# A change to a kernel

A Trainium2 kernel in raw Bass. Each change is traced through the code before it is run; then its result is given, and at the end why.

## The inputs

The reference program's inputs, by name, type and shape:

~~~text
x: float32 [16, 512, 128]
adj: int32 [16, 512, 512]
L0_gnn_W: float32 [128, 128]
L0_gnn_a: float32 [1, 256]
L1_gnn_W: float32 [128, 128]
L1_gnn_a: float32 [256, 1]
L2_gnn_W_w: float32 [128, 128]
L2_gnn_W_b: float32 [128]
L2_gnn_ai_w: float32 [1, 128]
L2_gnn_ai_b: float32 [1]
L2_gnn_aj_w: float32 [1, 128]
L2_gnn_aj_b: float32 [1]
L3_gnn_adj: float32 [1]
L3_gnn_weight: float32 [4, 128, 128]
L3_gnn_bias: float32 [128]
~~~

## The kernel

This version passes the check below. Parts that the changes do not touch are left out, as marked.

~~~python
from contextlib import ExitStack
import concourse.bass as bass
from concourse import mybir
F32 = mybir.dt.float32
BF16 = mybir.dt.bfloat16
I32 = mybir.dt.int32
ALU = mybir.AluOpType
ACT = mybir.ActivationFunctionType
AX = mybir.AxisListType
P = 128
G = 16
N = 512
D = 128
C = N // P
REL = 4
EPS = 1e-5
SLOPE = 0.2
FLOOR = 1e-30
TINY = 1e-37
LAYERS = 3
S1, S2 = 129, 130
FIRST, ALL_STEPS = -4, 2 + G * (LAYERS + 1)
LAST_ATTENTION, ATTENTION_END = G * LAYERS - 4, G * LAYERS + 3
R_EIGHTY, EXPONENT, BIAS, Z, RZ = range(5)
class Item:
    def __init__(self, l, g, r):
        self.l, self.g, self.r, self.b, self.m = l, g, r % 4, r % 2, g % 8
        self.done = g + (G * l + 1)
        self.of_layer = g + 1
def item(n):
    return Item(n // G, n % G, n % G) if n >= 0 else None
def build(nc, x, adj, adj_rows, w_in, w_out, a_in, b2, ab2, w3, b3, out):
    ctx = ExitStack()
    with ctx:
        def sb(name, shape, dt=F32):
            return ctx.enter_context(nc.sbuf_tensor(name, shape, dt))
        def pb(name, shape, dt=F32):
            return ctx.enter_context(nc.psum_tensor(name, shape, dt))
        sems = {}
        def sem(name):
            if name not in sems:
                sems[name] = ctx.enter_context(nc.semaphore(name))
            return sems[name]
        X = sb("X", [P, G, C, D])
        MT = sb("MT", [P, G, C, N], BF16)
# ... lines 46 to 49 left out
        empty_col = sb("empty_col", [P, G, C])
        x_cur = sb("x_cur", [P, C, D])
        xT = sb("xT", [P, 2, N])
        x_sum = sb("x_sum", [P, 2])
        hx = sb("hx", [P, 4, C, 132])
        h_mean = sb("h_mean", [P, 8, D])
        h_scaled = sb("h_scaled", [P, 2, C, 132])
        smax_own = sb("smax_own", [P, 2])
        smax = sb("smax", [P, 2])
        shifts = sb("shifts", [P, 2, 3])
        factors_raw = sb("factors_raw", [P, 2, 3, C])
        factors = sb("factors", [P, 2, 3, C])
        q_rows = sb("q_rows", [P, N])
        edge = sb("edge", [P, C, N])
        PT = sb("PT", [P, 2, C, N])
        col_tmp = sb("col_tmp", [P, 2, 5, C])
        col_full = sb("col_full", [P, G, C])
        residual = sb("residual", [P, 2, C, D])
        lin = residual
        mean_term = sb("mean_term", [P, 2, C, D])
        z_row = sb("z_row", [P, 2, C])
        rz_row = sb("rz_row", [P, 2, C])
        y = sb("y", [P, 2, C, D])
        elu_exp = sb("elu_exp", [P, C, D])
        stats = sb("stats", [P, C, 6])
        mean_var = sb("mean_var", [P, 2, C, 2])
        var_eps = sb("var_eps", [P, 2, C])
        rstd = sb("rstd", [P, 2, C])
# ... lines 78 to 84 left out
        col_sum = sb("col_sum", [P, 2, C])
# ... lines 86 to 95 left out
        bias2_hi = sb("bias2_hi", [P, 130], BF16)
        bias2_mid = sb("bias2_mid", [P, 130], BF16)
        bias2_rest = sb("bias2_rest", [P, 130])
        bias2_parts = sb("bias2_parts", [P, 130], BF16)
        rank_one = sb("rank_one", [P, 2, P], BF16)
        bias2_col = sb("bias2_col", [P, 1])
        bias3 = sb("bias3", [P, D])
        ab2_sb = sb("ab2_sb", [P, 2])
        shift_k = sb("shift_k", [P, 5])
        b2_a = sb("b2_a", [P, 2])
        floor_col = sb("floor_col", [P, 1])
        minus_full = sb("minus_full", [P, G, C])
        flag_int = sb("flag_int", [P, 1], I32)
        xT_ps = pb("xT_ps", [P, N])
        h_ps = pb("h_ps", [P, 2, 512])
        rows_ps = pb("rows_ps", [P, N])
        o_ps = [pb(f"o_ps{b}", [P, C, 256]) for b in range(2)]
        h_all_ps = h_ps[:, :, 0:260].rearrange("p k (c w) -> p k c w", c=2)
        smax_ps, h_mean_ps = h_ps[:, 0, 260:260 + P], h_ps[:, 1, 260:260 + D]
        def h_chunk_ps(c, width):
            return h_ps[:, c // 2, (c % 2) * 130:(c % 2) * 130 + width]
        sums_ps = (xT_ps, rows_ps)
        block = ctx.enter_context(nc.Block())
        def halves_of(chunks):
            return chunks.rearrange("p (k c) w -> p k c w", k=2)
        def pipeline(slot, begin, end, items):
            for n in range(begin, end):
                slot(lambda k, n=n: item(n + k) if n + k < items else None, n)
        def last_layers(attention_slot, relation_slot):
            def slot(at, n):
                if n < ATTENTION_END:
                    attention_slot(lambda k: at(k) if at(k) and at(k).l < LAYERS else None, n)
                relation_slot(lambda k: at(k) if at(k) and at(k).l == LAYERS else None, n)
            return slot
        def halves(it):
            return it.of_layer + (G if it.l == 2 else 0)
        def settle(eng):
            eng.wait_ge(sem("ready"), 1)
        def not_binary(eng):
            eng.wait_ge(sem("flag"), 1)
            return eng.value_load(flag_int[0:1, 0:1], min_val=0, max_val=1) > 0
        @block.sync
        def _(sp):
            def load_x(it):
                sp.dma_start(X[:, it.g, :, :], x[it.g, :, :, :]).then_inc(sem(f"x_in{it.g}"), 16)
# ... lines 141 to 156 left out
        W_IN, B_IN = 16 * 3, 16 * 3
        @block.gpsimd
        def _(pool):
# ... lines 160 to 167 left out
            def load_mask(it):
                pool.dma_start(MT[:, it.g, :, :], adj[it.g, :, :, :]).then_inc(sem(f"mask_in{it.g}"), 16)
            def mean(it):
                if it.l == 2:
                    if it.g >= 2:
                        pool.wait_ge(sem("y_lin"), it.of_layer - 2)
                elif it.g >= 2:
                    pool.wait_ge(sem("residual"), it.done - 2)
                pool.wait_ge(sem("h_mean"), halves(it))
                if it.l == 0:
                    pool.wait_ge(sem("empty_row"), it.of_layer)
                pool.tensor_tensor(mean_term[:, it.b, :, :],
                                   h_mean[:, it.m, :].unsqueeze(1).broadcast_to([P, C, D]),
                                   empty_row[:, it.g, :].unsqueeze(2).broadcast_to([P, C, D]),
                                   ALU.mult).then_inc(sem("mean_raw"), 1)
            def add_residual(it):
                if it.g >= 2:
                    pool.wait_ge(sem("y_sum"), it.done - 2)
                pool.wait_ge(sem(f"x_in{it.g}"), 16)
                pool.wait_ge(sem("mean_raw"), it.done)
                pool.tensor_tensor(residual[:, it.b, :, :], X[:, it.g, :, :], mean_term[:, it.b, :, :],
                                   ALU.add).then_inc(sem("residual"), 1)
            def scale_h(it):
                if it.l == 1:
                    pool.wait_ge(sem("rz_col"), it.of_layer)
                    by, first = col_tmp[:, it.b, RZ, :], 1
                else:
                    pool.wait_ge(sem("factors"), halves(it))
                    by, first = factors[:, it.b, 2, :], 0
                if it.l > 0 or it.g >= 2:
                    pool.wait_ge(sem("att"), it.done - 2)
                pool.tensor_tensor(h_scaled[:, it.b, :, first:1 + D], hx[:, it.r, :, first:1 + D],
                                   by.unsqueeze(2).broadcast_to([P, C, 1 + D - first]),
                                   ALU.mult).then_inc(sem("h_scaled"), 1)
            def find_rstd(it):
                pool.wait_ge(sem("mean_var"), it.done)
                pool.tensor_tensor(var_eps[:, it.b, :], mean_var[:, it.b, :, 1], eps_tile[:], ALU.add)\
                    .then_inc(sem("var_eps"), 1)
                pool.wait_ge(sem("var_eps"), it.done)
                pool.tensor_tensor(rstd[:, it.b, :], var_eps[:, it.b, :], neg_half[:], ALU.pow)\
                    .then_inc(sem("rstd"), 1)
            def find_offset(it):
                pool.tensor_tensor(neg_mean[:, it.b, :], mean_var[:, it.b, :, 0], minus_one[:], ALU.mult)\
                    .then_inc(sem("neg_mean"), 1)
                pool.wait_ge(sem("rstd"), it.done)
                pool.wait_ge(sem("neg_mean"), it.done)
                pool.tensor_tensor(offset[:, it.b, :], neg_mean[:, it.b, :], rstd[:, it.b, :], ALU.mult)\
                    .then_inc(sem("offset"), 1)
            def elu_low(it):
                pool.wait_ge(sem("elu_exp"), it.done - G)
                pool.tensor_tensor(elu_exp[:, :, :], elu_exp[:, :, :], X[:, it.g, :, :], ALU.add)\
                    .then_inc(sem("elu_low"), 1)
            def attention_slot(at, n):
                if at(8) and at(8).l == 0:
                    load_mask(at(8))
                if at(1) and at(1).l != 1:
                    scale_h(at(1))
                if at(-1) and at(-1).l == 1:
                    elu_low(at(-1))
                if at(-1) and at(-1).l == 0:
                    mean(at(-1))
                    add_residual(at(-1))
                if at(1) and at(1).l == 2:
                    mean(at(1))
                if at(-1) and at(-1).l == 2:
                    elu_low(at(-1))
                if at(-2):
                    find_rstd(at(-2))
                    find_offset(at(-2))
                if at(1) and at(1).l == 1:
                    scale_h(at(1))
            def relation_slot(at, n):
                if at(1):
                    it = at(1)
                    pool.wait_ge(sem("y_sum"), it.done - 2)
                    pool.wait_ge(sem("x_new"), it.done - G)
                    pool.tensor_tensor(residual[:, it.b, :, :], X[:, it.g, :, :],
                                       bias3[:, :].unsqueeze(1).broadcast_to([P, C, D]),
                                       ALU.add).then_inc(sem("residual"), 1)
                if at(-1):
                    find_rstd(at(-1))
                    find_offset(at(-1))
            def redo():
                with pool.Fori(0, G) as g:
                    for l in range(LAYERS):
# ... lines 253 to 265 left out
                        else:
                            pool.wait_ge(sem("re_terms"), k)
                            pool.tensor_tensor(h_scaled[:, 0, :, 0:1 + D], hx[:, 0, :, 0:1 + D],
                                               factors[:, 0, 2, :].unsqueeze(2).broadcast_to([P, C, 1 + D]),
                                               ALU.mult).then_inc(sem("re_scaled"), 1)
                            pool.wait_ge(sem("re_empty"), k_outer)
                            pool.tensor_tensor(mean_term[:, 0, :, :],
                                               h_mean[:, 0, :].unsqueeze(1).broadcast_to([P, C, D]),
                                               empty_row[:, 0, :].unsqueeze(2).broadcast_to([P, C, D]),
                                               ALU.mult).then_inc(sem("re_mean"), 1)
                        if l > 0:
                            settle(pool)
# ... lines 278 to 284 left out
                    pool.tensor_tensor(residual[:, 0, :, :], X[:, g, :, :],
                                       bias3[:, :].unsqueeze(1).broadcast_to([P, C, D]),
                                       ALU.add).then_inc(sem("re_residual"), 1)
                    redo_offset(g * (LAYERS + 1) + (LAYERS + 1))
            def redo_offset(k):
# ... lines 290 to 310 left out
        def _(pe):
# ... lines 312 to 318 left out
            def transpose_x(rows):
                for c in range(C):
                    last = pe.transpose(xT_ps[:, c * P:(c + 1) * P], rows[:, c, :], ident[:])
                return last
            def next_transpose(it):
                if it.l > 0 or it.g >= 1:
                    pe.wait_ge(sem("xT"), it.done - 1)
                if it.l == 0:
                    pe.wait_ge(sem(f"x_in{it.g}"), 16)
                else:
                    pe.wait_ge(sem("x_new"), it.done - G)
                transpose_x(X[:, it.g, :, :]).then_inc(sem("xT_ps"), 1)
# ... lines 331 to 344 left out
            def project(it):
                pe.wait_ge(sem("xT"), it.done)
                if it.l > 0 or it.g >= 1:
                    pe.wait_ge(sem("hx"), it.done - 1)
                    pe.wait_ge(sem("smax"), it.done - 1)
                if it.l == 2 and it.g == 0:
                    pe.wait_ge(sem("bias2_parts"), 1)
                last = project_layer(it.l, it.b)
                last.then_inc(sem("h_ps"), 1)
            def spread_max(it):
                pe.wait_ge(sem("smax_own"), it.done)
                pe.transpose(smax_ps, smax_own[:, it.b:it.b + 1].broadcast_to([P, P]), ident[:])\
                    .then_inc(sem("smax_ps"), 1)
            def spread_rows(it):
                if it.l == 1:
                    pe.wait_ge(sem("hx"), it.done)
                else:
                    pe.wait_ge(sem("factors"), halves(it))
                last = item(it.done - 2)
                if last and last.l == 1:
                    pe.wait_ge(sem("edge_lin"), last.of_layer * C)
                elif last:
                    pe.wait_ge(sem("PT"), last.done * C)
                for c in range(C):
                    col = hx[:, it.r, c, S1:S1 + 1] if it.l == 1 else factors[:, it.b, 0, c:c + 1]
                    last = pe.transpose(rows_ps[:, c * P:(c + 1) * P], col.broadcast_to([P, P]), ident[:])
                last.then_inc(sem("rows_ps"), 1)
            def attend(it):
                pe.wait_ge(sem("PT"), it.done * C)
                pe.wait_ge(sem("h_scaled"), it.done)
                if it.done > 2 and item(it.done - 3).l == 0:
                    pe.wait_ge(sem("y_sum"), it.done - 2)
                first = 1 if it.l == 1 else 0
                for ic in range(C):
                    for jc in range(C):
                        last = pe.matmul(o_ps[it.b][:, ic, first:1 + D], PT[:, it.b, jc, ic * P:(ic + 1) * P],
                                         h_scaled[:, it.b, jc, first:1 + D], start=(jc == 0), stop=(jc == C - 1))
                last.then_inc(sem("att"), 1)
            def attention_slot(at, n):
                if at(1):
                    spread_rows(at(1))
                if at(2):
                    spread_max(at(2))
                if n == G + 2:
                    pe.wait_ge(sem("flag_own"), 1)
                    pe.wait_ge(sem("xT"), at(3).done)
                    pe.transpose(xT_ps[:, 0:P], flag_own[:, 0:1].broadcast_to([P, P]), ident[:])\
                        .then_inc(sem("flag_ps"), 1)
                    pe.wait_ge(sem("flag_max"), 1)
                if at(4):
                    next_transpose(at(4))
                if at(3):
                    project(at(3))
                if n == -1:
                    pe.wait_ge(sem("b_in"), B_IN)
                    pe.matmul(o_ps[1][:, 0, 0:2], bias2_col[:, 0:1].broadcast_to([P, P]), a_cols[:, 2, :],
                              start=True, stop=True).then_inc(sem("b2_ps"), 1)
                if at(0):
                    attend(at(0))
            def gather(it):
                pe.wait_ge(sem("split"), it.of_layer)
                if it.g == 0:
                    pe.wait_ge(sem("xT"), G * LAYERS)
                elif it.g == 1:
                    pe.wait_ge(sem("PT"), G * LAYERS * C)
                else:
                    pe.wait_ge(sem("sum_taken"), it.of_layer - 2)
                for jc in range(C):
                    for part in range(3):
# ... lines 414 to 416 left out
            def project_sum(it):
                pe.wait_ge(sem("sum_taken"), it.of_layer)
                if it.g < 2:
                    pe.wait_ge(sem("y_lin"), G - 1 + it.g)
                else:
                    pe.wait_ge(sem("y_sum"), it.done - 2)
                for c in range(C):
                    last = pe.matmul(o_ps[it.b][:, c, 1:1 + D], xT[:, it.b, c * P:(c + 1) * P], w_rel[:, 0, :],
                                     start=True, stop=True)
                last.then_inc(sem("att"), 1)
            def relation_slot(at, n):
                if at(1):
                    gather(at(1))
                if at(0):
                    project_sum(at(0))
# ... lines 432 to 481 left out
        def _(act):
# ... lines 483 to 493 left out
            def take_xT(it):
                act.wait_ge(sem("xT_ps"), it.done)
                if it.l > 0 or it.g >= 2:
                    act.wait_ge(sem("h_ps"), it.done - 2)
                extra = dict(accum_out=x_sum[:, it.b:it.b + 1]) if it.l in (0, 2) else {}
                act.activation(xT[:, it.b, :], xT_ps[:], ACT.Copy, **extra).then_inc(sem("xT"), 1)
            def take_h(it):
                act.wait_ge(sem("h_ps"), it.done)
                if it.l in (0, 2):
                    if it.l > 0 or it.g >= 8:
                        act.wait_ge(sem("mean_raw"), halves(it) - 8)
                    act.activation(h_mean[:, it.m, :], h_mean_ps, ACT.Copy,
                                   scale=1.0 / N).then_inc(sem("h_mean"), 1)
                act.copy(halves_of(hx[:, it.r, :, 1:131]), h_all_ps).then_inc(sem("hx"), 1)
            def node_factors(it):
                act.wait_ge(sem("smax"), it.done)
                act.activation(shifts[:, it.b, :], shift_k[:, 0:3], ACT.Copy, scale=smax[:, it.b:it.b + 1])\
                    .then_inc(sem("shifts"), 1)
                act.wait_ge(sem("shifts"), it.done)
                if it.l > 0 or it.g >= 2:
                    act.wait_ge(sem("PT"), (it.done - 2) * C)
                    act.wait_ge(sem("h_scaled"), it.done - 2)
                raw = factors_raw[:, it.b, :, :]
                act.activation(raw[:, 0, :], hx[:, it.r, :, S1], ACT.Relu, scale=1 - SLOPE,
                               bias=shifts[:, it.b, 0:1])
                act.activation(raw[:, 1, :], hx[:, it.r, :, S2], ACT.Exp, scale=1 - SLOPE,
                               bias=shifts[:, it.b, 1:2])
                act.activation(raw[:, 2, :], hx[:, it.r, :, S2], ACT.Exp, scale=SLOPE,
                               bias=shifts[:, it.b, 2:3]).then_inc(sem("factors_raw"), 1)
                act.wait_ge(sem("factors_raw"), halves(it))
                act.activation(factors[:, it.b, 0, :], raw[:, 0, :], ACT.Exp, scale=-1.0)
                act.activation(factors[:, it.b, 1:3, :], raw[:, 1:3, :], ACT.Identity, bias=floor_col[:, 0:1])\
                    .then_inc(sem("factors"), 1)
            def column_exponents(it):
                act.wait_ge(sem("smax"), it.done)
                act.activation(shifts[:, it.b, 0:2], shift_k[:, 3:5], ACT.Copy, scale=smax[:, it.b:it.b + 1])\
                    .then_inc(sem("shifts"), 1)
                act.wait_ge(sem("shifts"), it.done)
                act.activation(col_tmp[:, it.b, EXPONENT, :], hx[:, it.r, :, S2], ACT.Relu, scale=1 - SLOPE,
                               bias=shifts[:, it.b, 0:1]).then_inc(sem("exponent"), 1)
            def take_rows(it):
                act.wait_ge(sem("rows_ps"), it.done)
                if it.g >= 1:
                    act.wait_ge(sem("edge_lin"), (it.of_layer - 1) * C)
                act.activation(q_rows[:, :], rows_ps[:], ACT.Copy, scale=SLOPE).then_inc(sem("rows_taken"), 1)
            def edges(it, cs):
                if cs[0] == 0:
                    act.wait_ge(sem("col_bias"), it.of_layer)
                for c in cs:
                    act.wait_ge(sem("edge_lin"), it.g * C + (c + 1))
                    act.activation(edge[:, c, :], edge[:, c, :], ACT.Exp, bias=col_tmp[:, it.b, BIAS, c:c + 1],
                                   scale=col_full[:, it.g, c:c + 1]).then_inc(sem("edge"), 1)
            def elu(it):
                if it.l > 1 or it.g >= 1:
                    act.wait_ge(sem("elu_exp"), it.done - (G + 1))
                if it.l == 1:
                    act.wait_ge(sem("att"), it.done)
                    lin_ps = o_ps[it.b][:, :, 1:1 + D]
                    act.activation(elu_low_arg[:, :, :], lin_ps, ACT.Relu, scale=-1.0)\
                        .then_inc(sem("elu_low_arg"), 1)
                else:
                    act.wait_ge(sem("y_lin"), it.of_layer)
                    act.activation(elu_low_arg[:, :, :], lin[:, it.b, :, :], ACT.Relu, scale=-1.0)\
                        .then_inc(sem("elu_low_arg"), 1)
                if it.done > G + 1:
                    act.wait_ge(sem("y_sum"), it.done - 1)
                act.wait_ge(sem("elu_low_arg"), it.done - G)
                act.activation(elu_exp[:, :, :], elu_low_arg[:, :, :], ACT.Exp, scale=-1.0)\
                    .then_inc(sem("elu_exp"), 1)
            def normalize(b, g, offset_sem, done, name):
                act.wait_ge(offset_sem, done)
                for c in range(C):
                    last = act.activation(X[:, g, c, :], y[:, b, c, :], ACT.Identity, bias=offset[:, b, c:c + 1],
                                          scale=rstd[:, b, c:c + 1])
                last.then_inc(sem(name), 1)
            def take_norm(it):
                normalize(it.b, it.g, sem("offset"), it.done, "x_new")
            def flag(it):
                act.wait_ge(sem(f"mask_in{it.g}"), 16)
                if it.g >= 1:
                    act.wait_ge(sem("flag_sum"), it.of_layer - 1)
                act.activation(square_out[:, :], MT[:, it.g, :, :].rearrange("p c i -> p (c i)"), ACT.Square,
                               bias=minus_half[:, 0:1], accum_out=flag_sum[:, it.g, :])\
                    .then_inc(sem("flag_sum"), 1)
            def attention_slot(at, n):
                if at(1) and at(1).l == 1:
                    take_rows(at(1))
                if at(-1) and at(-1).l == 1:
                    elu(at(-1))
                if at(1) and at(1).l == 1:
                    edges(at(1), (0, 1))
                if at(2) and at(2).l in (0, 2):
                    node_factors(at(2))
                if at(2) and at(2).l == 1:
                    column_exponents(at(2))
                if at(-1) and at(-1).l == 2:
                    elu(at(-1))
                if at(1) and at(1).l == 1:
                    edges(at(1), (2, 3))
                if at(-3) and at(-3).l != 1:
                    take_norm(at(-3))
                if at(-2) and at(-2).l == 1:
                    take_norm(at(-2))
                if at(3):
                    take_h(at(3))
                if at(4):
                    take_xT(at(4))
                if n == -1:
                    act.wait_ge(sem("b2_ps"), 1)
                    act.copy(b2_a[:, :], o_ps[1][:, 0, 0:2]).then_inc(sem("b2_a"), 1)
                if at(0) and at(0).l == 0:
                    flag(at(0))
            def relation_slot(at, n):
                if at(3):
                    it = at(3)
                    act.wait_ge(sem("split_rest"), it.of_layer)
                    act.copy(split[:, it.r, 1, :, :], rest[:, it.b, :, :]).then_inc(sem("split_mid"), 1)
                if at(4):
                    it = at(4)
                    act.wait_ge(sem("x_new"), it.done - G)
                    if it.g >= 4:
                        act.wait_ge(sem("sums"), it.of_layer - 4)
                    act.copy(split[:, it.r, 0, :, :], X[:, it.g, :, :]).then_inc(sem("split_hi"), 1)
                if at(1):
                    it = at(1)
                    act.wait_ge(sem("sums"), it.of_layer)
                    if it.g >= 2:
                        act.wait_ge(sem("att"), it.done - 2)
# ... lines 622 to 627 left out
            def redo():
                with act.Fori(0, G) as g:
                    for l in range(LAYERS):
# ... lines 631 to 635 left out
                        if l != 1:
                            act.activation(h_mean[:, 0, :], h_mean_ps, ACT.Copy,
                                           scale=1.0 / N).then_inc(sem("re_h_mean"), 1)
                        act.copy(halves_of(hx[:, 0, :, 1:131]), h_all_ps).then_inc(sem("re_hx"), 1)
                        act.wait_ge(sem("re_smax"), k)
                        k0 = 3 if l == 1 else 0
                        act.activation(shifts[:, 0, 0:3 if l != 1 else 2], shift_k[:, k0:5 if l == 1 else 3], ACT.Copy,
                                       scale=smax[:, 0:1]).then_inc(sem("re_shifts"), 1)
                        act.wait_ge(sem("re_shifts"), k)
                        if l == 1:
                            act.activation(col_tmp[:, 0, EXPONENT, :], hx[:, 0, :, S2], ACT.Relu, scale=1 - SLOPE,
                                           bias=shifts[:, 0, 0:1]).then_inc(sem("re_terms"), 1)
                            act.wait_ge(sem("re_rows"), k)
                            act.activation(q_rows[:, :], rows_ps[:], ACT.Copy, scale=SLOPE)\
                                .then_inc(sem("re_rows_taken"), 1)
                            for c in range(C):
                                act.wait_ge(sem("re_edge_lin"), g * C + (c + 1))
                                act.activation(edge[:, c, :], edge[:, c, :], ACT.Exp, bias=col_tmp[:, 0, BIAS, c:c + 1],
                                               scale=col_full[:, 0, c:c + 1]).then_inc(sem("re_edge"), 1)
                        else:
                            raw = factors_raw[:, 0, :, :]
# ... lines 657 to 660 left out
                            act.activation(raw[:, 2, :], hx[:, 0, :, S2], ACT.Exp, scale=SLOPE,
                                           bias=shifts[:, 0, 2:3]).then_inc(sem("re_raw"), 1)
                            act.wait_ge(sem("re_raw"), g * 2 + (1 if l == 0 else 2))
                            act.activation(factors[:, 0, 0, :], raw[:, 0, :], ACT.Exp, scale=-1.0)
                            act.activation(factors[:, 0, 1:3, :], raw[:, 1:3, :], ACT.Identity, bias=floor_col[:, 0:1])\
                                .then_inc(sem("re_terms"), 1)
                        if l > 0:
# ... lines 668 to 670 left out
                            else:
                                act.wait_ge(sem("re_lin"), g * 2 + 2)
                                high = lin[:, 0, :, :]
                            act.activation(elu_low_arg[:, :, :], high, ACT.Relu, scale=-1.0).then_inc(sem("re_elu_arg"), 1)
                            act.wait_ge(sem("re_elu_arg"), g * 2 + l)
                            act.activation(elu_exp[:, :, :], elu_low_arg[:, :, :], ACT.Exp, scale=-1.0)\
# ... lines 677 to 688 left out
            def redo_norm(g, k):
                settle(act)
                act.wait_ge(sem("re_offset"), k)
                for c in range(C):
                    last = act.activation(X[:, g, c, :], y[:, 0, c, :], ACT.Identity, bias=offset[:, 0, c:c + 1],
                                          scale=rstd[:, 0, c:c + 1])
                last.then_inc(sem("re_x"), 1)
# ... lines 696 to 701 left out
        def _(dve):
# ... lines 703 to 708 left out
            for f, value in enumerate((1 - SLOPE, SLOPE - 1, -SLOPE, 1 - SLOPE, SLOPE)):
                dve.memset(shift_k[:, f:f + 1], value)
            dve.memset(hx[:, :, :, 0:1], 1.0).then_inc(sem("ones"), 1)
            def split_bias2():
                dve.wait_ge(sem("b2_a"), 1)
                dve.tensor_tensor(bias2[:, D:D + 2], b2_a[:, :], ab2_sb[:, :], ALU.add).then_inc(sem("bias2"), 1)
                dve.wait_ge(sem("bias2"), 1)
                dve.tensor_copy(bias2_hi[:, :], bias2[:, :]).then_inc(sem("bias2"), 1)
                dve.wait_ge(sem("bias2"), 2)
                dve.tensor_copy(bias2_parts[0:1, :], bias2_hi[0:1, :])
                dve.tensor_tensor(bias2_rest[:, :], bias2[:, :], bias2_hi[:, :], ALU.subtract)\
                    .then_inc(sem("bias2"), 1)
                dve.wait_ge(sem("bias2"), 3)
                dve.tensor_copy(bias2_mid[:, :], bias2_rest[:, :]).then_inc(sem("bias2"), 1)
                dve.wait_ge(sem("bias2"), 4)
                dve.tensor_copy(bias2_parts[32:33, :], bias2_mid[32:33, :])
                dve.tensor_tensor(bias2_parts[64:65, :], bias2_rest[64:65, :], bias2_mid[64:65, :], ALU.subtract)\
                    .then_inc(sem("bias2_parts"), 1)
            def own_max(it):
                dve.wait_ge(sem("hx"), it.done)
                if it.l == 1:
                    dve.tensor_scalar(col_tmp[:, it.b, R_EIGHTY, :], hx[:, it.r, :, S2], 1 - SLOPE, None,
                                      ALU.mult).then_inc(sem("r_eighty"), 1)
                s = S1 if it.l == 1 else S2
                dve.tensor_reduce(smax_own[:, it.b:it.b + 1], hx[:, it.r, :, s], AX.X, ALU.max)\
                    .then_inc(sem("smax_own"), 1)
            def take_max(it):
                dve.wait_ge(sem("smax_ps"), it.done)
                dve.tensor_reduce(smax[:, it.b:it.b + 1], smax_ps, AX.X, ALU.max).then_inc(sem("smax"), 1)
            def column_terms(it):
                t = col_tmp[:, it.b, :, :]
                dve.wait_ge(sem("exponent"), it.of_layer)
                dve.scalar_tensor_tensor(out=t[:, BIAS, :], in0=t[:, EXPONENT, :], scalar=shifts[:, it.b, 1:2],
                                         in1=minus_full[:, it.g, :], op0=ALU.add, op1=ALU.mult)\
                    .then_inc(sem("col_bias"), 1)
                dve.wait_ge(sem("rows_taken"), it.of_layer)
                for c in range(C):
                    dve.scalar_tensor_tensor(out=edge[:, c, :], in0=rows_ps[:], scalar=t[:, R_EIGHTY, c:c + 1],
                                             in1=q_rows[:, :], op0=ALU.add, op1=ALU.max)\
                        .then_inc(sem("edge_lin"), 1)
            def weights(it, cs):
                if cs[0] == 0:
                    if it.l > 0 or it.g >= 2:
                        dve.wait_ge(sem("att"), it.done - 2)
                    if it.l != 1:
                        dve.wait_ge(sem("rows_ps"), it.done)
                    if it.l == 0:
                        dve.wait_ge(sem(f"mask_in{it.g}"), 16)
                for c in cs:
                    m = MT[:, it.g, c, :]
                    if it.l == 1:
                        dve.wait_ge(sem("edge"), it.g * C + (c + 1))
                        dve.scalar_tensor_tensor(out=PT[:, it.b, c, :], in0=m, scalar=empty_col[:, it.g, c:c + 1],
                                                 in1=edge[:, c, :], op0=ALU.max, op1=ALU.mult,
                                                 accum_out=col_tmp[:, it.b, Z, c:c + 1]).then_inc(sem("PT"), 1)
                    else:
                        extra = dict(accum_out=col_sum[:, it.b, c:c + 1]) if it.l == 0 else {}
                        dve.scalar_tensor_tensor(out=PT[:, it.b, c, :], in0=rows_ps[:],
                                                 scalar=factors[:, it.b, 1, c:c + 1], in1=m, op0=ALU.max,
                                                 op1=ALU.mult, **extra).then_inc(sem("PT"), 1)
            def find_empty_columns(it):
                dve.wait_ge(sem("PT"), it.done * C)
                dve.tensor_scalar(empty_col[:, it.g, :], col_sum[:, it.b, :], 0.0, None, ALU.is_equal)\
                    .then_inc(sem("empty_col"), 1)
            def column_sums(it):
                dve.wait_ge(sem("PT"), it.done * C)
                z = col_tmp[:, it.b, Z, :]
                dve.tensor_scalar(z, z, TINY, None, ALU.max).then_inc(sem("z_col"), 1)
            def column_factors(it):
                dve.wait_ge(sem("z_col"), it.of_layer)
                dve.reciprocal(col_tmp[:, it.b, RZ, :], col_tmp[:, it.b, Z, :]).then_inc(sem("rz_col"), 1)
            def row_sums(it):
                dve.wait_ge(sem("att"), it.done)
                if it.l == 0:
                    dve.tensor_scalar(empty_row[:, it.g, :], o_ps[it.b][:, :, 0], 0.0, None, ALU.is_equal)\
                        .then_inc(sem("empty_row"), 1)
                dve.tensor_scalar(z_row[:, it.b, :], o_ps[it.b][:, :, 0], TINY, None, ALU.max)\
                    .then_inc(sem("z_row"), 1)
            def row_factors(it):
                dve.wait_ge(sem("z_row"), halves(it))
                dve.reciprocal(rz_row[:, it.b, :], z_row[:, it.b, :]).then_inc(sem("rz_row"), 1)
            def take_out(it):
                o = o_ps[it.b]
                if it.l not in (0, 2):
                    dve.wait_ge(sem("att"), it.done)
                if it.l == 2:
                    dve.wait_ge(sem("y_sum"), it.done - 2)
                elif it.l > 0 or it.g >= 2:
                    dve.wait_ge(sem("x_new"), it.done - 2)
                if it.l in (0, 2):
                    dve.wait_ge(sem("rz_row"), halves(it))
                    if it.l == 0:
                        dve.wait_ge(sem("residual"), it.done)
                    else:
                        dve.wait_ge(sem("mean_raw"), halves(it))
                    add, to = (residual, y) if it.l == 0 else (mean_term, lin)
                    for c in range(C):
                        last = dve.scalar_tensor_tensor(out=to[:, it.b, c, :], in0=o[:, c, 1:1 + D],
                                                        scalar=rz_row[:, it.b, c:c + 1], in1=add[:, it.b, c, :],
                                                        op0=ALU.mult, op1=ALU.add)
                    last.then_inc(sem("y_sum" if it.l == 0 else "y_lin"), 1)
                else:
                    dve.wait_ge(sem("residual"), it.of_layer + G)
                    dve.tensor_tensor(y[:, it.b, :, :], o[:, :, 1:1 + D], residual[:, it.b, :, :],
                                      ALU.add).then_inc(sem("y_sum"), 1)
            def add_elu(it):
                dve.wait_ge(sem("elu_low"), it.done - G)
                dve.wait_ge(sem("x_new"), it.done - 2)
                high = o_ps[it.b][:, :, 1:1 + D] if it.l == 1 else lin[:, it.b, :, :]
                dve.scalar_tensor_tensor(out=y[:, it.b, :, :], in0=high, scalar=0.0,
                                         in1=elu_exp[:, :, :], op0=ALU.max, op1=ALU.add).then_inc(sem("y_sum"), 1)
            def moments(b, y_sem, stats_sem, done):
                dve.wait_ge(y_sem, done)
                for c in range(C):
                    last = dve.bn_stats(stats[:, c, :], y[:, b, c, :])
                last.then_inc(stats_sem, 1)
            def mean_and_variance(b, stats_sem, done, name):
                settle(dve)
                dve.wait_ge(stats_sem, done)
                for c in range(C):
                    last = dve.bn_aggr(mean_var[:, b, c, :], stats[:, c, :])
                last.then_inc(sem(name), 1)
            def finish(it):
                if it.l > 0 or it.g >= 1:
                    dve.wait_ge(sem("mean_var"), it.done - 1)
                moments(it.b, sem("y_sum"), sem("stats"), it.done)
            def aggregate(it):
                mean_and_variance(it.b, sem("stats"), it.done, "mean_var")
            def attention_slot(at, n):
                if n == G - 1:
                    dve.wait_ge(sem("empty_col"), G)
                    dve.tensor_scalar(minus_full[:, :, :], empty_col[:, :, :], -1.0, None, ALU.add)
                    dve.tensor_scalar(col_full[:, :, :], empty_col[:, :, :], -1.0, 1.0, ALU.mult, ALU.add)\
                        .then_inc(sem("col_full"), 1)
                    dve.wait_ge(sem("col_full"), 1)
                if n == 0:
                    split_bias2()
                if at(-1) and at(-1).l in (0, 2):
                    row_sums(at(-1))
                if at(2):
                    take_max(at(2))
                if at(-1) and at(-1).l in (0, 2):
                    row_factors(at(-1))
                if at(1) and at(1).l == 1:
                    column_terms(at(1))
                if at(-2) and at(-2).l == 0:
                    take_out(at(-2))
                if at(-1) and at(-1).l == 2:
                    take_out(at(-1))
                if at(-2) and at(-2).l == 2:
                    add_elu(at(-2))
                if at(-2) and at(-2).l != 1:
                    finish(at(-2))
                if at(1):
                    weights(at(1), (0, 1))
                if at(-2) and at(-2).l != 1:
                    aggregate(at(-2))
                if at(-1) and at(-1).l == 1:
                    add_elu(at(-1))
                if at(-1) and at(-1).l == 1:
                    finish(at(-1))
                if at(1):
                    weights(at(1), (2, 3))
                if at(3):
                    own_max(at(3))
                if at(1) and at(1).l == 1:
                    column_sums(at(1))
                if at(-1) and at(-1).l == 1:
                    aggregate(at(-1))
                if at(1) and at(1).l == 0:
                    find_empty_columns(at(1))
                if at(1) and at(1).l == 1:
                    column_factors(at(1))
                if n == G + 1:
                    dve.wait_ge(sem("flag_sum"), G)
                    dve.tensor_reduce(flag_own[:, 0:1], flag_sum[:, :, 0], AX.X, ALU.max).then_inc(sem("flag_own"), 1)
                    dve.wait_ge(sem("flag_ps"), 1)
                    dve.tensor_reduce(flag_own[:, 1:2], xT_ps[:, 0:P], AX.X, ALU.max).then_inc(sem("flag_max"), 1)
                    dve.wait_ge(sem("flag_max"), 1)
                    dve.tensor_scalar(flag_int[:, :], flag_own[:, 1:2], 0.25 * C * N, None, ALU.is_gt)\
                        .then_inc(sem("flag"), 1)
            def relation_slot(at, n):
                if at(-1):
                    take_out(at(-1))
                    finish(at(-1))
                if at(3):
                    it = at(3)
                    dve.wait_ge(sem("split_mid"), it.of_layer)
                    dve.tensor_tensor(split[:, it.r, 2, :, :], rest[:, it.b, :, :], split[:, it.r, 1, :, :],
                                      ALU.subtract).then_inc(sem("split"), 1)
                if at(4):
                    it = at(4)
                    dve.wait_ge(sem("split_hi"), it.of_layer)
                    if it.g >= 2:
                        dve.wait_ge(sem("split"), it.of_layer - 2)
                    dve.tensor_tensor(rest[:, it.b, :, :], X[:, it.g, :, :], split[:, it.r, 0, :, :], ALU.subtract)\
                        .then_inc(sem("split_rest"), 1)
                if at(-1):
                    aggregate(at(-1))
            def redo():
                dve.sem_inc(sem("re_adj_free"), 1)
                with dve.Fori(0, G) as g:
                    dve.wait_ge(sem("re_in"), g * 32 + 32)
                    for l in range(LAYERS):
# ... lines 913 to 918 left out
                        if l == 1:
# ... lines 920 to 922 left out
                            dve.wait_ge(sem("re_mask"), g * 2 + 2)
                            dve.tensor_scalar(MT[:, g, :, :], positive, 1.0, None, ALU.mult).then_inc(sem("re_positive"), 1)
                            dve.tensor_reduce(col_sum[:, 0, :], positive, AX.X, ALU.add)\
                                .then_inc(sem("re_col_sum"), 1)
# ... lines 927 to 936 left out
                        if l == 1:
                            dve.tensor_scalar(col_tmp[:, 0, R_EIGHTY, :], hx[:, 0, :, S2], 1 - SLOPE, None,
                                              ALU.mult).then_inc(sem("re_r_eighty"), 1)
                        dve.tensor_reduce(smax_own[:, 0:1], hx[:, 0, :, S1 if l == 1 else S2], AX.X, ALU.max)\
                            .then_inc(sem("re_own"), 1)
                        dve.wait_ge(sem("re_max_ps"), k)
                        dve.tensor_reduce(smax[:, 0:1], smax_ps, AX.X, ALU.max).then_inc(sem("re_smax"), 1)
                        if l == 1:
                            redo_columns(g, k)
                        else:
                            dve.wait_ge(sem("re_rows"), k)
                            for c in range(C):
                                dve.scalar_tensor_tensor(out=PT[:, 0, c, :], in0=rows_ps[:],
                                                         scalar=factors[:, 0, 1, c:c + 1], in1=MT[:, g, c, :],
                                                         op0=ALU.max, op1=ALU.mult).then_inc(sem("re_PT"), 1)
                            dve.wait_ge(sem("re_att"), k)
                            dve.tensor_scalar(empty_row[:, 0, :], o_ps[0][:, :, 0], 0.0, None, ALU.is_equal)\
# ... lines 954 to 1018 left out
            def redo_moments(k):
                moments(0, sem("re_y"), sem("re_stats"), k)
                mean_and_variance(0, sem("re_stats"), k, "re_mean_var")
# ... lines 1022 to 1025 left out
def kernel(x, adj, L0_gnn_W, L0_gnn_a, L1_gnn_W, L1_gnn_a, L2_gnn_W_w, L2_gnn_W_b, L2_gnn_ai_w, L2_gnn_ai_b,
# ... lines 1027 to 1046 left out
    args = [nc.dram_tensor(name, a.shape, mybir.dt.from_np(a.dtype), kind="ExternalInput").ap()
            for name, a in arrays.items()]
    out = nc.dram_tensor("out", (G, P, C, D), F32, kind="ExternalOutput").ap()
# ... lines 1050 to 1053 left out
~~~

## The check

Each version is built for the chip and then run in the instruction-level simulator with its race detector on. The run must end, and the outputs must be finite and agree with the reference within bounds. A version can fail by a data race, a semaphore race, a deadlock, NaN or inf, wrong values, a read of memory that it has not written, or a refusal by the build. The simulator fills memory that was never written with NaN and refuses most reads of bytes that still belong to an earlier tile. The race detector takes semaphore waits and drains, with what follows from them, as order. Queue order serves between TensorE's matmuls and transposes, except in the row-tile case below; on another engine it does not order a compute instruction's write after an earlier compute instruction's read, whatever the distance. It also counts as data races, when nothing orders them, two engines on one PSUM bank and 32-partition quadrant, reads included; two matmuls from different row tiles of one tiling mode into one bank and quadrant; and two Pool instructions in which different Q7 cores both read or both write the same 16 partitions, the cores being counted from each operand's start partition. A wait on an engine's compute instruction covers its earlier compute instructions. Most reads of SBUF or PSUM bytes last written under another tensor's name are refused, padding included.

## Change 1, to the kernel above

~~~diff
--- before.py
+++ after.py
@@ -21,7 +21,8 @@
 S1, S2 = 129, 130
 FIRST, ALL_STEPS = -4, 2 + G * (LAYERS + 1)
 LAST_ATTENTION, ATTENTION_END = G * LAYERS - 4, G * LAYERS + 3
-R_EIGHTY, EXPONENT, BIAS, Z, RZ = range(5)
+R_EIGHTY, EXPONENT, BIAS, Z, RZ, ABOVE, BELOW, HINGE, WEIGHT = range(9)
+LOWEST, BIG = -430.0, 3e38
 class Item:
     def __init__(self, l, g, r):
         self.l, self.g, self.r, self.b, self.m = l, g, r % 4, r % 2, g % 8
@@ -62,7 +63,7 @@
         q_rows = sb("q_rows", [P, N])
         edge = sb("edge", [P, C, N])
         PT = sb("PT", [P, 2, C, N])
-        col_tmp = sb("col_tmp", [P, 2, 5, C])
+        col_tmp = sb("col_tmp", [P, 2, 9, C])
         col_full = sb("col_full", [P, G, C])
         residual = sb("residual", [P, 2, C, D])
         lin = residual
@@ -105,6 +106,7 @@
         b2_a = sb("b2_a", [P, 2])
         floor_col = sb("floor_col", [P, 1])
         minus_full = sb("minus_full", [P, G, C])
+        big_col = sb("big_col", [P, G, C])
         flag_int = sb("flag_int", [P, 1], I32)
         xT_ps = pb("xT_ps", [P, N])
         h_ps = pb("h_ps", [P, 2, 512])
@@ -357,7 +359,7 @@
                     .then_inc(sem("smax_ps"), 1)
             def spread_rows(it):
                 if it.l == 1:
-                    pe.wait_ge(sem("hx"), it.done)
+                    pe.wait_ge(sem("below"), it.of_layer)
                 else:
                     pe.wait_ge(sem("factors"), halves(it))
                 last = item(it.done - 2)
@@ -366,7 +368,7 @@
                 elif last:
                     pe.wait_ge(sem("PT"), last.done * C)
                 for c in range(C):
-                    col = hx[:, it.r, c, S1:S1 + 1] if it.l == 1 else factors[:, it.b, 0, c:c + 1]
+                    col = col_tmp[:, it.b, BELOW, c:c + 1] if it.l == 1 else factors[:, it.b, 0, c:c + 1]
                     last = pe.transpose(rows_ps[:, c * P:(c + 1) * P], col.broadcast_to([P, P]), ident[:])
                 last.then_inc(sem("rows_ps"), 1)
             def attend(it):
@@ -509,7 +511,7 @@
                 act.wait_ge(sem("smax"), it.done)
                 act.activation(shifts[:, it.b, :], shift_k[:, 0:3], ACT.Copy, scale=smax[:, it.b:it.b + 1])\
                     .then_inc(sem("shifts"), 1)
-                act.wait_ge(sem("shifts"), it.done)
+                act.wait_ge(sem("shifts"), halves(it))
                 if it.l > 0 or it.g >= 2:
                     act.wait_ge(sem("PT"), (it.done - 2) * C)
                     act.wait_ge(sem("h_scaled"), it.done - 2)
@@ -524,25 +526,16 @@
                 act.activation(factors[:, it.b, 0, :], raw[:, 0, :], ACT.Exp, scale=-1.0)
                 act.activation(factors[:, it.b, 1:3, :], raw[:, 1:3, :], ACT.Identity, bias=floor_col[:, 0:1])\
                     .then_inc(sem("factors"), 1)
-            def column_exponents(it):
-                act.wait_ge(sem("smax"), it.done)
-                act.activation(shifts[:, it.b, 0:2], shift_k[:, 3:5], ACT.Copy, scale=smax[:, it.b:it.b + 1])\
-                    .then_inc(sem("shifts"), 1)
-                act.wait_ge(sem("shifts"), it.done)
-                act.activation(col_tmp[:, it.b, EXPONENT, :], hx[:, it.r, :, S2], ACT.Relu, scale=1 - SLOPE,
-                               bias=shifts[:, it.b, 0:1]).then_inc(sem("exponent"), 1)
+            def column_hinge(it):
+                act.wait_ge(sem("above"), it.of_layer)
+                act.activation(col_tmp[:, it.b, HINGE, :], col_tmp[:, it.b, ABOVE, :], ACT.Exp, scale=SLOPE - 1)\
+                    .then_inc(sem("hinge"), 1)
             def take_rows(it):
                 act.wait_ge(sem("rows_ps"), it.done)
                 if it.g >= 1:
                     act.wait_ge(sem("edge_lin"), (it.of_layer - 1) * C)
-                act.activation(q_rows[:, :], rows_ps[:], ACT.Copy, scale=SLOPE).then_inc(sem("rows_taken"), 1)
-            def edges(it, cs):
-                if cs[0] == 0:
-                    act.wait_ge(sem("col_bias"), it.of_layer)
-                for c in cs:
-                    act.wait_ge(sem("edge_lin"), it.g * C + (c + 1))
-                    act.activation(edge[:, c, :], edge[:, c, :], ACT.Exp, bias=col_tmp[:, it.b, BIAS, c:c + 1],
-                                   scale=col_full[:, it.g, c:c + 1]).then_inc(sem("edge"), 1)
+                act.activation(q_rows[:, :], rows_ps[:], ACT.Exp, scale=SLOPE)
+                act.activation(rows_ps[:], rows_ps[:], ACT.Exp).then_inc(sem("rows_taken"), 1)
             def elu(it):
                 if it.l > 1 or it.g >= 1:
                     act.wait_ge(sem("elu_exp"), it.done - (G + 1))
@@ -580,16 +573,12 @@
                     take_rows(at(1))
                 if at(-1) and at(-1).l == 1:
                     elu(at(-1))
-                if at(1) and at(1).l == 1:
-                    edges(at(1), (0, 1))
                 if at(2) and at(2).l in (0, 2):
                     node_factors(at(2))
                 if at(2) and at(2).l == 1:
-                    column_exponents(at(2))
+                    column_hinge(at(2))
                 if at(-1) and at(-1).l == 2:
                     elu(at(-1))
-                if at(1) and at(1).l == 1:
-                    edges(at(1), (2, 3))
                 if at(-3) and at(-3).l != 1:
                     take_norm(at(-3))
                 if at(-2) and at(-2).l == 1:
@@ -726,26 +715,32 @@
                     .then_inc(sem("bias2_parts"), 1)
             def own_max(it):
                 dve.wait_ge(sem("hx"), it.done)
-                if it.l == 1:
-                    dve.tensor_scalar(col_tmp[:, it.b, R_EIGHTY, :], hx[:, it.r, :, S2], 1 - SLOPE, None,
-                                      ALU.mult).then_inc(sem("r_eighty"), 1)
                 s = S1 if it.l == 1 else S2
                 dve.tensor_reduce(smax_own[:, it.b:it.b + 1], hx[:, it.r, :, s], AX.X, ALU.max)\
                     .then_inc(sem("smax_own"), 1)
             def take_max(it):
                 dve.wait_ge(sem("smax_ps"), it.done)
                 dve.tensor_reduce(smax[:, it.b:it.b + 1], smax_ps, AX.X, ALU.max).then_inc(sem("smax"), 1)
-            def column_terms(it):
-                t = col_tmp[:, it.b, :, :]
-                dve.wait_ge(sem("exponent"), it.of_layer)
-                dve.scalar_tensor_tensor(out=t[:, BIAS, :], in0=t[:, EXPONENT, :], scalar=shifts[:, it.b, 1:2],
-                                         in1=minus_full[:, it.g, :], op0=ALU.add, op1=ALU.mult)\
-                    .then_inc(sem("col_bias"), 1)
+            def node_terms(it):
+                dve.wait_ge(sem("smax"), it.done)
+                if it.g >= 2:
+                    dve.wait_ge(sem("rows_ps"), it.done - 2)
+                dve.tensor_scalar(col_tmp[:, it.b, BELOW, :], hx[:, it.r, :, S1], smax[:, it.b:it.b + 1], LOWEST,
+                                  ALU.subtract, ALU.max).then_inc(sem("below"), 1)
+                dve.tensor_scalar(col_tmp[:, it.b, ABOVE, :], hx[:, it.r, :, S2], smax[:, it.b:it.b + 1], 0.0,
+                                  ALU.add, ALU.max).then_inc(sem("above"), 1)
+            def column_weight(it):
+                dve.wait_ge(sem("hinge"), it.of_layer)
+                dve.wait_ge(sem("big_col"), it.of_layer)
+                dve.tensor_tensor(col_tmp[:, it.b, WEIGHT, :], col_tmp[:, it.b, HINGE, :], big_col[:, it.g, :],
+                                  ALU.max).then_inc(sem("col_weight"), 1)
+            def edges(it):
                 dve.wait_ge(sem("rows_taken"), it.of_layer)
+                dve.wait_ge(sem("col_weight"), it.of_layer)
                 for c in range(C):
-                    dve.scalar_tensor_tensor(out=edge[:, c, :], in0=rows_ps[:], scalar=t[:, R_EIGHTY, c:c + 1],
-                                             in1=q_rows[:, :], op0=ALU.add, op1=ALU.max)\
-                        .then_inc(sem("edge_lin"), 1)
+                    dve.scalar_tensor_tensor(out=edge[:, c, :], in0=q_rows[:, :],
+                                             scalar=col_tmp[:, it.b, WEIGHT, c:c + 1], in1=rows_ps[:],
+                                             op0=ALU.mult, op1=ALU.max).then_inc(sem("edge_lin"), 1)
             def weights(it, cs):
                 if cs[0] == 0:
                     if it.l > 0 or it.g >= 2:
@@ -757,9 +752,9 @@
                 for c in cs:
                     m = MT[:, it.g, c, :]
                     if it.l == 1:
-                        dve.wait_ge(sem("edge"), it.g * C + (c + 1))
+                        dve.wait_ge(sem("edge_lin"), it.g * C + (c + 1))
                         dve.scalar_tensor_tensor(out=PT[:, it.b, c, :], in0=m, scalar=empty_col[:, it.g, c:c + 1],
-                                                 in1=edge[:, c, :], op0=ALU.max, op1=ALU.mult,
+                                                 in1=edge[:, c, :], op0=ALU.max, op1=ALU.min,
                                                  accum_out=col_tmp[:, it.b, Z, c:c + 1]).then_inc(sem("PT"), 1)
                     else:
                         extra = dict(accum_out=col_sum[:, it.b, c:c + 1]) if it.l == 0 else {}
@@ -770,6 +765,8 @@
                 dve.wait_ge(sem("PT"), it.done * C)
                 dve.tensor_scalar(empty_col[:, it.g, :], col_sum[:, it.b, :], 0.0, None, ALU.is_equal)\
                     .then_inc(sem("empty_col"), 1)
+                dve.tensor_scalar(big_col[:, it.g, :], col_sum[:, it.b, :], 0.0, BIG, ALU.is_equal, ALU.mult)\
+                    .then_inc(sem("big_col"), 1)
             def column_sums(it):
                 dve.wait_ge(sem("PT"), it.done * C)
                 z = col_tmp[:, it.b, Z, :]
@@ -835,12 +832,6 @@
             def aggregate(it):
                 mean_and_variance(it.b, sem("stats"), it.done, "mean_var")
             def attention_slot(at, n):
-                if n == G - 1:
-                    dve.wait_ge(sem("empty_col"), G)
-                    dve.tensor_scalar(minus_full[:, :, :], empty_col[:, :, :], -1.0, None, ALU.add)
-                    dve.tensor_scalar(col_full[:, :, :], empty_col[:, :, :], -1.0, 1.0, ALU.mult, ALU.add)\
-                        .then_inc(sem("col_full"), 1)
-                    dve.wait_ge(sem("col_full"), 1)
                 if n == 0:
                     split_bias2()
                 if at(-1) and at(-1).l in (0, 2):
@@ -850,7 +841,9 @@
                 if at(-1) and at(-1).l in (0, 2):
                     row_factors(at(-1))
                 if at(1) and at(1).l == 1:
-                    column_terms(at(1))
+                    edges(at(1))
+                if at(2) and at(2).l == 1:
+                    node_terms(at(2))
                 if at(-2) and at(-2).l == 0:
                     take_out(at(-2))
                 if at(-1) and at(-1).l == 2:
@@ -877,6 +870,8 @@
                     aggregate(at(-1))
                 if at(1) and at(1).l == 0:
                     find_empty_columns(at(1))
+                if at(2) and at(2).l == 1:
+                    column_weight(at(2))
                 if at(1) and at(1).l == 1:
                     column_factors(at(1))
                 if n == G + 1:
~~~

### Trace

1. Hunks in order.
- Names: col_tmp indices 5 to 8 (ABOVE, BELOW, HINGE, WEIGHT), with LOWEST and BIG.
- `col_tmp` goes from 5 to 9 rows (+128 B per partition); `big_col` [P, G, C] is new (+256 B).
- `spread_rows` for l=1 waits on "below" and transposes BELOW into rows_ps, in place of hx S1.
- `node_factors` waits on "shifts" at halves(it).
- ACT: `column_exponents` and `edges` go; `column_hinge` arrives ("above" to "hinge"). `take_rows` writes q_rows with Exp, then overwrites rows_ps with Exp.
- ACT slot: the calls change to match.
- DVE: the R_EIGHTY write goes; `node_terms`, `column_weight` and `edges` replace `column_terms`.
- `weights` for l=1 waits on edge_lin and uses min in place of mult.
- `find_empty_columns` also writes big_col.
- DVE slot: the minus_full/col_full block goes and the new calls enter.

2. Space and operand legality. Growth is 384 B per partition, and the full total cannot be formed from the printed lines. `edges` reads q_rows (SBUF) and rows_ps (PSUM), so only one tensor input is in PSUM. The ACT write to rows_ps is fp32; the Trainium skill's PSUM page allows 4-byte ScalarE writes. The pointer scalar smax is [P,1] fp32. Nothing is illegal here.

3. Semaphore counts. "shifts" used to be incremented by all three layers. Now l=0 gives 16 and l=2 gives 16. `halves(it)` is of_layer for l=0 and of_layer+16 for l=2: item 0 waits 1, item 32 waits 17, item 47 waits 32. The counts match. "below", "above", "hinge" and "col_weight" rise once per l=1 item and are awaited at of_layer, 1 to 16. edge_lin still rises four times per item, so the `it.g * C + (c + 1)` wait runs 1 to 64. big_col rises 16 times in layer 0.

4. Does the new order deadlock? Take item 16. In slot 14 DVE runs `node_terms` (smax at 17, from `take_max` just before), then `column_weight` late in the slot; between them ACT's `column_hinge` needs only "above". In slot 15 PE's `spread_rows` needs "below" at 1, ACT's `take_rows` needs rows_ps at 17, and DVE's `edges` needs rows_taken and col_weight at 1. Each wait points to an earlier slot or an earlier position. Middle item 20: "rows_ps" at 19 in `node_terms` (slot 18) comes from PE slot 17. Last item 31 runs its terms in slot 29 and its edges in slot 30. ACT's `elu` before `column_hinge` needs att of item n-1, from PE's preceding slot. No cycle appears.

5. Is big_col[g] written before it is read? Item 16 reads g=0 in slot 14, and item 0 wrote it in slot -1, under that name; the wait is big_col at 1. Item 31 waits 16. `weights` also reads empty_col, whose explicit wait at `n == G - 1` is gone. For g=0 the wait on big_col covers the earlier empty_col instruction on DVE, and the same holds item by item. That read is ordered.

6. Reuse of the col_tmp rows, two items apart. BELOW(18) overwrites what PE read for 16: the line `dve.wait_ge(sem("rows_ps"), it.done - 2)` closes it. ABOVE(18) follows ACT's read for 16, since `column_weight(16)` waited on "hinge". HINGE(18) follows the DVE read for 16, because ACT's wait on "above" covers earlier DVE instructions. WEIGHT(18) follows `edges(16)`, which DVE's own edge_lin wait in `weights` covers.

7. Reuse of edge. `edges(17)` writes edge on DVE after `weights(16)` read it on DVE, so queue order alone would not do. `column_sums(16)` executes `dve.wait_ge(sem("PT"), it.done * C)` in the earlier slot, which covers all four reads. Reuse of col_sum: item 2's weights (slot 1) follow big_col's read for item 0 (slot -1); `row_factors` for item 0 waits on z_row earlier in slot 1, and that covers the older DVE instructions.

8. hx reuse: `take_h(20)` overwrites slot 0, which `node_terms(16)` read. ACT waits h_ps at 21, PE's `project(20)` waited smax at 20, and that DVE increment comes after `node_terms(16)`. Closed.

9. rows_ps across engines. PE writes it; ACT waits rows_ps; DVE waits rows_taken; the next PE transpose waits `sem("edge_lin"), last.of_layer * C`. So PE, ACT and DVE take the bank in turn.

10. Within ACT, `take_rows` now holds
`act.activation(q_rows[:, :], rows_ps[:], ACT.Exp, scale=SLOPE)`
`act.activation(rows_ps[:], rows_ps[:], ACT.Exp).then_inc(sem("rows_taken"), 1)`.
The first reads all 512 columns of rows_ps; the second writes the same 512 columns. Does anything order that write after that read? The first activation has no increment, and no wait or drain stands between the two. The waits on rows_ps and edge_lin both come before the first. The race check does not take queue order on ACT as ordering a write after an earlier read, whatever the distance. The pair is therefore unordered. The second's own read and write are a single instruction and are not the issue; the race is the first's read against the second's write.

11. Could an indirect path close it? An order would need a semaphore incremented at or after the first activation and awaited before the second. The only increment is rows_taken on the second itself, and its consumer `edges` runs later. The Trainium skill's PSUM page calls the ScalarE queue strict FIFO, but that does not meet this check's rule on write after read. Elsewhere this ACT program puts a wait of its own before such an overwrite: `elu` waits on "elu_exp" before rewriting elu_low_arg. Here nothing closes it, and the pair occurs for all 16 items of layer 1.

12. Values. BELOW is at most 0 and at least -430, so exp(0.2·BELOW) stays near 4.5e-38 or above and exp(BELOW) may be 0. HINGE is at most 1, so edge is at most 1 for a non-empty column, and min with a 0/1 mask gives edge or 0. For an empty column 3e38·4.5e-38 is about 13, so min(1, edge) is 1. With ABOVE above 0, max(exp(b), exp(0.2b − 0.8a)) is the leaky form; at 0 it reduces to exp(0.2b). No overflow or wrong value appears. The redo path's column code is partly left out and its use of col_full cannot be judged.

13. Weighing: counts, cross-engine orders and arithmetic hold. The one open place is the in-place Exp on rows_ps directly after another ACT read of it. It is certain on every schedule and is met first at item 16, in slot 15. The forecast is a data race.

Verdict before the run: it fails with a data race (chance of passing: 7 in 100).

### Result

The version passed the check. It also gave the right result on a Trainium2 chip.

## Why change 1 passed

A near version read memory that it had not written, or went out of bounds:

~~~text
RuntimeError: Attempt to read data for sbuf tensor big_col (id: 69) accessed memory that's uninitialized
~~~

From that version to this one:

~~~diff
--- before.py
+++ after.py
@@ -512,5 +512,5 @@
                 act.activation(shifts[:, it.b, :], shift_k[:, 0:3], ACT.Copy, scale=smax[:, it.b:it.b + 1])\
                     .then_inc(sem("shifts"), 1)
-                act.wait_ge(sem("shifts"), it.done)
+                act.wait_ge(sem("shifts"), halves(it))
                 if it.l > 0 or it.g >= 2:
                     act.wait_ge(sem("PT"), (it.done - 2) * C)
@@ -732,4 +732,5 @@
             def column_weight(it):
                 dve.wait_ge(sem("hinge"), it.of_layer)
+                dve.wait_ge(sem("big_col"), it.of_layer)
                 dve.tensor_tensor(col_tmp[:, it.b, WEIGHT, :], col_tmp[:, it.b, HINGE, :], big_col[:, it.g, :],
                                   ALU.max).then_inc(sem("col_weight"), 1)
@@ -765,4 +766,6 @@
                 dve.tensor_scalar(empty_col[:, it.g, :], col_sum[:, it.b, :], 0.0, None, ALU.is_equal)\
                     .then_inc(sem("empty_col"), 1)
+                dve.tensor_scalar(big_col[:, it.g, :], col_sum[:, it.b, :], 0.0, BIG, ALU.is_equal, ALU.mult)\
+                    .then_inc(sem("big_col"), 1)
             def column_sums(it):
                 dve.wait_ge(sem("PT"), it.done * C)
@@ -830,9 +833,4 @@
                 mean_and_variance(it.b, sem("stats"), it.done, "mean_var")
             def attention_slot(at, n):
-                if n == G - 1:
-                    dve.wait_ge(sem("empty_col"), G)
-                    dve.tensor_scalar(big_col[:, :, :], empty_col[:, :, :], BIG, None, ALU.mult)\
-                        .then_inc(sem("big_col"), 1)
-                    dve.wait_ge(sem("big_col"), 1)
                 if n == 0:
                     split_bias2()
~~~

The new access most easily broken is the read of `big_col` in `column_weight`. It runs at `at(2)`, so item 16 reads g=0 in slot 14. `find_empty_columns` now writes `big_col[:, it.g, :]` per item, item 0 in slot -1 and item 15 in slot 14, ahead of `column_weight`. The line `dve.wait_ge(sem("big_col"), it.of_layer)` asks 1 for item 16 and 16 for item 31, so each column is written and awaited first.

The near version wrote the whole of `big_col` at `if n == G - 1:`, slot 15, and `column_weight` had no wait on it. Its slot 14 read therefore preceded any write. The message names `big_col` as uninitialized, and `column_weight` holds the only read of that new tensor. The check's rule on memory never written decides that run.

The in-place `act.activation(rows_ps[:], rows_ps[:], ACT.Exp)` was not reported. No printed line puts a wait between it and the earlier read. The pass conflicts with the check's wording on a write after a read, and nothing printed explains why. The chip's right result is a separate observation; the Trainium skill calls ScalarE's queue strict FIFO, which alone does not prove the pair safe. Across engines, `rows_ps`, `rows_taken` and `edge_lin` order that bank.

The trace in hindsight. Step 10 went wrong as a forecast: it took the q_rows Exp, which reads `rows_ps[:]`, and the next line, which rewrites `rows_ps[:]`, as a certain reported race. Its reading of the code is right: neither a semaphore nor a drain separates the two, and step 11 found no indirect order. What was assumed is that the stated rule catches this pair, where the second instruction also reads the same bytes before writing them. The run shows it was not reported; the reason is not printed, so no cause in the detector can be named. Step 13 then turned one unprotected pair on a single in-order queue into a race "certain on every schedule", which the passing run does not bear out.

Step 11's comparison with `elu` is true to the code, but the run shows that the check did not demand such a wait here. Step 5 had the real risk right and quoted counts that recount correctly: g=0 written in slot -1, read in slot 14, waits 1 to 16. The values of step 12 also recount.

To carry over. When a table moves from one bulk write to per-item writes, or its reader runs items ahead, compare the slot of the first read with the slot of the first write and check the wait count item by item.
